# A change to a kernel

A Trainium2 kernel in Tile for eight cores. Each change is traced through the code before it is run; then its result is given, and at the end why.

## The inputs

From the reference program:

~~~python
kernel_name = 'mk_seq_postln_d1_jaxref_r8_a51fd0'
~~~

The reference program's inputs, by name, type and shape, before any split over the cores:

~~~text
L0_attn_x: bfloat16 [4, 1024, 128]
L0_attn_w_aq: bfloat16 [128, 8, 128]
L0_attn_w_ak: bfloat16 [128, 8, 128]
L0_attn_w_av: bfloat16 [128, 8, 128]
L0_attn_w_ao: bfloat16 [8, 128, 128]
L0_ffn_w1_w: bfloat16 [512, 128]
L0_ffn_w1_s: bfloat16 [512]
L0_ffn_w2_w: bfloat16 [512, 128]
L0_ffn_w2_s: bfloat16 [512]
L0_ffn_h1_w: bfloat16 [512, 512]
L0_ffn_h1_s: bfloat16 [512]
L0_ffn_h2_w: bfloat16 [512, 512]
L0_ffn_h2_s: bfloat16 [512]
L0_ffn_w3_w: bfloat16 [128, 512]
L0_ffn_w3_s: bfloat16 [128]
~~~

## The kernel

This version passes the check below.

~~~python
import numpy as np
import ml_dtypes
from contextlib import ExitStack
import concourse.bass as bass
from concourse import mybir
from concourse.libnrt import (
    PhysicalAddress,
    get_dma_mask_from_physical,
    logical_to_physical_core_id,
)
F32 = mybir.dt.float32
BF16 = mybir.dt.bfloat16
ACT = mybir.ActivationFunctionType
ALU = mybir.AluOpType
ENG = mybir.EngineType
NH = 4
T = 1024
EPS = 1e-5
ALL = ("core_a", "core_b", "hbm")
CHUNKS = {"W": (0, 4), "U": (4, 2), "V": (6, 2)}
def input_shard_spec():
    spec = {
        "L0_attn_x": (("core_a", "core_b"), None, None),
        "L0_attn_w_aq": (None, "hbm", None),
        "L0_attn_w_ak": (None, "hbm", None),
        "L0_attn_w_av": (None, "hbm", None),
        "L0_attn_w_ao": ("hbm", None, None),
    }
    for n in ("w1", "w2", "h1", "h2", "w3"):
        spec[f"L0_ffn_{n}_w"] = (ALL, None)
        spec[f"L0_ffn_{n}_s"] = (ALL,)
    return spec
def _tables():
    pos = np.arange(T, dtype=np.float64)
    freq = np.power(10000.0, -np.arange(64, dtype=np.float64) / 64)
    ang = freq[:, None] * pos[None, :]
    cos = np.cos(ang)
    sin = np.sin(ang)
    tab = np.zeros((128, 2, 2, 512), np.float64)
    for half in range(2):
        for row in (0, 64):
            tab[row : row + 64, half, 0] = cos[:, half * 512 : half * 512 + 512]
            tab[row : row + 64, half, 1] = sin[:, half * 512 : half * 512 + 512]
    pair = np.zeros((128, 2, 128))
    for r in range(8):
        for a in range(16):
            pair[r * 16 + a, 0, (r // 2) * 16 + a] = 1
            pair[r * 16 + a, 1, 64 + (r // 2) * 16 + a] = 1
    small = np.concatenate([np.eye(128), pair.reshape(128, 256)], axis=1)
    bf = ml_dtypes.bfloat16
    return np.ascontiguousarray(tab.reshape(128, 2048)).astype(bf), small.astype(bf)
def _score_tiles(q0, nq):
    tiles = []
    cur, width = [], 0
    off = [(J, max(0, J + 1 - q0)) for J in range(q0 + nq - 1)]
    for J, i0 in sorted(off, key=lambda p: p[1]):
        w = (nq - i0) * 128
        for t in tiles:
            if t[1] + w <= 512:
                t[0].append((J, i0, nq - i0, t[1]))
                t[1] += w
                break
        else:
            tiles.append([[(J, i0, nq - i0, 0)], w])
    diag = [(q0 + i, i, 1, i * 128) for i in range(nq)]
    if nq * 128 + tiles[-1][1] <= 512:
        short = tiles.pop()
        tiles.append([diag + [(J, i0, n, c + nq * 128) for J, i0, n, c in short[0]], nq * 128 + short[1]])
    else:
        tiles.append([diag, nq * 128])
    return tiles[-1:] + tiles[:-1]
def kernel(tc, ins, outs):
    nc = tc.nc
    out = outs[0]
    x = ins["L0_attn_x"]
    tab_np, small_np = _tables()
    tab_d = nc.inline_tensor(tab_np, name="rope_tab")
    small_d = nc.inline_tensor(small_np, name="small_tab")
    V, G = nc.vector, nc.gpsimd
    es = ExitStack()
    with es:
        const = es.enter_context(tc.tile_pool(name="const", bufs=1))
        work = es.enter_context(tc.tile_pool(name="work", bufs=2))
        dram = es.enter_context(tc.tile_pool(name="dram", bufs=1, space=bass.MemoryType.DRAM))
        ps_s = es.enter_context(tc.tile_pool(name="ps_s", bufs=2, space=bass.MemoryType.PSUM))
        ps_r = es.enter_context(tc.tile_pool(name="ps_r", bufs=4, space=bass.MemoryType.PSUM))
        rx, snd, fin, gat = {}, {}, {}, {}
        for c, (q0, nq) in CHUNKS.items():
            rx[c] = const.tile([128, nq, 128], BF16, name=f"rx{c}")
            snd[c] = const.tile([128, nq, 128], BF16, name=f"snd{c}")
            fin[c] = const.tile([128, nq // 2, 128], BF16, name=f"fin{c}")
            gat[c] = dram.tile([4, nq * 128, 128], BF16, name=f"gat{c}")
        wmine = const.tile([128, 704], BF16, name="wmine")
        wall = const.tile([128, 8, 704], BF16, name="wall")
        cc = es.enter_context(
            tc.collective(
                replica_groups=[list(range(8))],
                shared_outs=[*(t[:] for t in rx.values()), *(t[:] for t in gat.values()), wall[:]],
                sems=7,
            )
        )
        sem_rx = dict(zip("WUV", cc.sems[0:3]))
        sem_gat = dict(zip("WUV", cc.sems[3:6]))
        sem_w = cc.sems[6]
        small = const.tile([128, 384], BF16, name="small")
        tab = const.tile([128, 2, 2, 512], BF16, name="tab")
        xn = const.tile([128, 8, 128], BF16, name="xn")
        wq = const.tile([128, 512], BF16, name="wq")
        wk = const.tile([128, 512], BF16, name="wk")
        wv = const.tile([128, 512], BF16, name="wv")
        wo = const.tile([128, 4, 128], BF16, name="wo")
        w12 = const.tile([128, 128], BF16, name="w12")
        h12 = const.tile([128, 512], BF16, name="h12")
        w3n = const.tile([16, 512], BF16, name="w3n")
        s12 = const.tile([128, 1], BF16, name="s12")
        sh12 = const.tile([128, 1], BF16, name="sh12")
        s3 = const.tile([16, 1], BF16, name="s3")
        ident = small[:, 0:128]
        xr = x[0].rearrange("(k p) m -> p k m", p=128)
        col = lambda n: ins[f"L0_ffn_{n}_s"][:].rearrange("(p o) -> p o", o=1)
        nc.sync.dma_start(out=xn[:, 0:4], in_=xr[:, 0:4])
        nc.scalar.dma_start(out=small[:, 0:128], in_=small_d[:, 0:128])
        nc.scalar.dma_start(out=wk[:], in_=ins["L0_attn_w_ak"][:].rearrange("m h d -> m (h d)"))
        nc.sync.dma_start(out=wq[:], in_=ins["L0_attn_w_aq"][:].rearrange("m h d -> m (h d)"))
        nc.sync.dma_start(out=tab[:, 0], in_=tab_d[:, 0:1024])
        nc.sync.dma_start(out=wv[:], in_=ins["L0_attn_w_av"][:].rearrange("m h d -> m (h d)"))
        nc.sync.dma_start(out=wo[:], in_=ins["L0_attn_w_ao"][:].rearrange("h d m -> d h m"))
        nc.sync.dma_start(out=xn[:, 4:8], in_=xr[:, 4:8])
        nc.sync.dma_start(out=tab[:, 1], in_=tab_d[:, 1024:2048])
        nc.sync.dma_start(out=h12[0:64], in_=ins["L0_ffn_h1_w"][:])
        nc.sync.dma_start(out=h12[64:128], in_=ins["L0_ffn_h2_w"][:])
        nc.sync.dma_start(out=w12[0:64], in_=ins["L0_ffn_w1_w"][:])
        nc.sync.dma_start(out=w12[64:128], in_=ins["L0_ffn_w2_w"][:])
        nc.sync.dma_start(out=w3n[:], in_=ins["L0_ffn_w3_w"][:])
        nc.sync.dma_start(out=small[:, 128:384], in_=small_d[:, 128:384])
        warm = const.tile([128, 512], BF16, name="warm")
        V.memset(warm[:], 0.0)
        warm_f = const.tile([128, 1], F32, name="warm_f")
        nc.scalar.activation(out=warm_f[:], in_=warm[:, 0:1], func=ACT.Exp)
        mhalf = const.tile([128, 2, 1], F32, name="mhalf")
        G.memset(mhalf[:], -0.5)
        vp = const.tile([128, 8, 4, 130], BF16, name="vp")
        G.memset(vp[:, :, :, 128:130], 1.0)
        with nc.allow_non_contiguous_dma(reason="small scale vectors"):
            G.dma_start(out=s12[0:64], in_=col("w1"))
            G.dma_start(out=s12[64:128], in_=col("w2"))
            G.dma_start(out=sh12[0:64], in_=col("h1"))
            G.dma_start(out=sh12[64:128], in_=col("h2"))
            G.dma_start(out=s3[:], in_=col("w3"))
        def warmup(n):
            pt = ps_s.tile([128, 1024], F32, name="pwarm", tag="s")
            for _ in range(n):
                nc.tensor.matmul(pt[:, 0:512], lhsT=warm[:, 0:128], rhs=warm[:], start=True, stop=True)
        xT = const.tile([128, 1024], BF16, name="xT")
        rot = {
            kind: [const.tile([128, 2, 1024], BF16, name=f"{kind}r{p}") for p in range(2)] for kind in "qk"
        }
        wraw = {"q": wq, "k": wk}
        wvT = const.tile([128, 512], BF16, name="wvT")
        wvo = const.tile([128, 512], BF16, name="wvo")
        def evac(eng, out, in_):
            if eng is V:
                V.tensor_copy(out, in_)
            else:
                nc.scalar.copy(out=out, in_=in_)
        def xpose(hf, eng):
            pt = ps_r.tile([128, 512], BF16, name="pt", tag="r")
            for k in range(4):
                nc.tensor.transpose(pt[:, k * 128 : k * 128 + 128], xn[:, hf * 4 + k, :], ident)
            evac(eng, xT[:, hf * 512 : hf * 512 + 512], pt[:])
        def rope(kind, p, hf, eng=None, eng2=None):
            rhs = xT[:, hf * 512 : hf * 512 + 512]
            ab = work.tile([128, 2, 512], BF16, name="ab", bufs=3)
            t = work.tile([128, 2, 2, 512], BF16, name="ropet", bufs=3)
            def part(eo):
                def go():
                    pr = ps_r.tile([128, 512], F32, name="pr", tag="r")
                    for hh in range(2):
                        c = (2 * p + hh) * 128 + eo * 64
                        nc.tensor.matmul(
                            pr[hh * 64 : hh * 64 + 64, :], lhsT=wraw[kind][:, c : c + 64], rhs=rhs, start=True, stop=True
                        )
                    evac(eng if eo == 0 else eng2, ab[:, eo, :], pr[:])
                    V.tensor_tensor(
                        out=t[:, eo],
                        in0=ab[:, eo, :].rearrange("p (o n) -> p o n", o=1).to_broadcast([128, 2, 512]),
                        in1=tab[:, hf],
                        op=ALU.mult,
                    )
                    if eo == 1:
                        dst = rot[kind][p]
                        c = slice(hf * 512, hf * 512 + 512)
                        V.tensor_tensor(out=dst[:, 0, c], in0=t[:, 0, 0], in1=t[:, 1, 1], op=ALU.subtract)
                        G.tensor_tensor(out=dst[:, 1, c], in0=t[:, 1, 0], in1=t[:, 0, 1], op=ALU.add)
                return go
            return [part(0), part(1)]
        def vprep():
            pt = ps_r.tile([128, 512], BF16, name="pt", tag="r")
            for h in range(4):
                nc.tensor.transpose(pt[:, h * 128 : h * 128 + 128], wv[:, h * 128 : h * 128 + 128], ident)
            nc.scalar.copy(out=wvT[:], in_=pt[:])
        def vprep2():
            pw = ps_r.tile([128, 512], F32, name="pw", tag="r")
            for h in range(4):
                nc.tensor.matmul(
                    pw[:, h * 128 : h * 128 + 128], lhsT=wvT[:, h * 128 : h * 128 + 128], rhs=wo[:, h, :], start=True, stop=True
                )
            nc.scalar.copy(out=wvo[:], in_=pw[:])
        def vproj(k, eng=None):
            def go():
                pv_ = ps_r.tile([128, 512], F32, name="pvp", tag="r")
                nc.tensor.matmul(pv_[:], lhsT=xT[:, k * 128 : k * 128 + 128], rhs=wvo[:], start=True, stop=True)
                evac(eng, vp[:, k, :, 0:128], pv_[:].rearrange("p (h d) -> p h d", h=4))
            return go
        w12s = const.tile([128, 128], BF16, name="w12s")
        h12s = const.tile([128, 512], BF16, name="h12s")
        w3s = const.tile([16, 512], BF16, name="w3s")
        def wscale():
            V.tensor_scalar(out=w12s[:], in0=w12[:], scalar1=s12[:], scalar2=None, op0=ALU.mult)
            for dst, src, sc in ((h12s, h12, sh12), (w3s, w3n, s3)):
                V.tensor_scalar(
                    out=dst[:].rearrange("p (k R j) -> p k R j", k=4, R=8),
                    in0=src[:].rearrange("p (R k j) -> p k R j", k=4, R=8),
                    scalar1=sc[:],
                    scalar2=None,
                    op0=ALU.mult,
                )
        def wpose():
            pt = ps_r.tile([128, 704], BF16, name="ptw", tag="r")
            nc.tensor.transpose(pt[:, 0:128], w12s[:], ident)
            for k in range(4):
                nc.tensor.transpose(pt[:, 128 + k * 128 : 256 + k * 128], h12s[:, k * 128 : k * 128 + 128], ident)
            for k in range(4):
                nc.tensor.transpose(pt[:, 640 + k * 16 : 656 + k * 16], w3s[:, k * 128 : k * 128 + 128], small[0:16, 0:16])
            V.tensor_copy(wmine[:].rearrange("p (j n) -> p n j", j=16), pt[:].rearrange("p (n j) -> p n j", j=16))
            inc = cc.remote_dma_broadcast_einops(wall[:], wmine[:], remote_sem=sem_w, repeat="R p n -> S p R n")
            cc.wait_inc(sem_w, inc, acquire=[wall[:]])
        wallv = wall[:].rearrange("p R (j n) -> p n (R j)", j=16)
        def w_l1(which, c):
            return wallv[:, which * 4 + c, :]
        def w_h(which, k, c):
            return wallv[:, 8 + k * 8 + which * 4 + c, :]
        def w_o(k):
            return wallv[:, 40 + k, :]
        acc = {c: const.tile([128, nq, 128], F32, name=f"acc{c}") for c, (q0, nq) in CHUNKS.items()}
        def attn(c, p):
            q0, nq = CHUNKS[c]
            tiles = _score_tiles(q0, nq)
            P = work.tile([128, 4, 2, 512], BF16, name="P", bufs=2)
            qr, kr = rot["q"][p], rot["k"][p]
            where = {}
            spieces = []
            for n, (items, width) in enumerate(tiles):
                for J, i0, ni, o in items:
                    for i in range(ni):
                        where[J, i0 + i] = (n, o + i * 128)
                def score(n=n, items=items, width=width):
                    ps = ps_s.tile([128, 2, 512], F32, name="ps", tag="s")
                    for J, i0, ni, o in items:
                        for eo in range(2):
                            for hh in range(2):
                                rows = slice(hh * 64, hh * 64 + 64)
                                qc = (q0 + i0) * 128
                                nc.tensor.matmul(
                                    ps[:, hh, o : o + ni * 128],
                                    lhsT=kr[rows, eo, J * 128 : J * 128 + 128],
                                    rhs=qr[rows, eo, qc : qc + ni * 128],
                                    start=(eo == 0),
                                    stop=(eo == 1),
                                )
                    nc.scalar.activation(
                        out=P[:, n, :, 0:width], in_=ps[:, :, 0:width], func=ACT.Exp, scale=1.0 / 128
                    )
                    if n == 0:
                        dg = P[:, n, :, 0 : nq * 128].rearrange("p h (b i) -> p h b i", i=128)
                        G.affine_select(
                            out=dg,
                            in_=dg,
                            pattern=[[0, 2], [0, nq], [1, 128]],
                            compare_op=ALU.is_ge,
                            fill=0.0,
                            base=0,
                            channel_multiplier=-1,
                        )
                spieces.append(score)
            def pvpart(hh, i0):
                def go():
                    pv = ps_r.tile([128, 2, 256], F32, name="pv", tag="r")
                    h = 2 * p + hh
                    for s in range(2):
                        last = q0 + i0 + s
                        for J in range(last + 1):
                            n, o = where[J, i0 + s]
                            nc.tensor.matmul(
                                pv[:, s, 0:129],
                                lhsT=P[:, n, hh, o : o + 128],
                                rhs=vp[:, J, h, 0:129],
                                start=(J == 0),
                                stop=(J == last),
                            )
                    rinv = work.tile([128, 2, 1], F32, name="rinv")
                    V.reciprocal(rinv[:], pv[:, :, 128:129])
                    tmp = work.tile([128, 2, 128], F32, name="tmp", bufs=3)
                    V.tensor_tensor(
                        out=tmp[:], in0=pv[:, :, 0:128], in1=rinv[:].to_broadcast([128, 2, 128]), op=ALU.mult
                    )
                    ac = acc[c][:, i0 : i0 + 2, :]
                    if h == 0:
                        V.scalar_tensor_tensor(
                            out=ac, in0=xn[:, q0 + i0 : q0 + i0 + 2, :], scalar=0.5, in1=tmp[:], op0=ALU.mult, op1=ALU.add
                        )
                    elif h == 3:
                        V.tensor_tensor(out=snd[c][:, i0 : i0 + 2, :], in0=ac, in1=tmp[:], op=ALU.add)
                    else:
                        G.tensor_tensor(out=ac, in0=ac, in1=tmp[:], op=ALU.add)
                return go
            return spieces, [pvpart(hh, i0) for hh in range(2) for i0 in range(0, nq, 2)]
        def a2a(c):
            inc = cc.remote_dma_broadcast_einops(
                rx[c][:], snd[c][:], remote_sem=sem_rx[c], rearrange="R (S a) k m -> S (R a) k m"
            )
            cc.wait_inc(sem_rx[c], inc, acquire=[rx[c][:]])
        def layernorm(src, dst, nt):
            st = work.tile([128, 2, 6], F32, name="st")
            mv = work.tile([128, 2, 2], F32, name="mv")
            for t in range(nt):
                V.bn_stats(out=st[:, t, :], in_=src[:, t, :])
                V.bn_aggr(out=mv[:, t, :], in_=st[:, t, :])
            ve = work.tile([128, 2, 1], F32, name="ve")
            V.tensor_scalar(out=ve[:, 0:nt], in0=mv[:, 0:nt, 1:2], scalar1=EPS, scalar2=None, op0=ALU.add)
            rstd = work.tile([128, 2, 1], F32, name="rstd")
            G.tensor_tensor(out=rstd[:, 0:nt], in0=ve[:, 0:nt], in1=mhalf[:, 0:nt], op=ALU.pow)
            for t in range(nt):
                V.tensor_scalar(
                    out=dst[:, t, :], in0=src[:, t, :], scalar1=mv[:, t, 0:1], scalar2=rstd[:, t, :], op0=ALU.subtract, op1=ALU.mult
                )
        def ffn(c):
            q0, nq = CHUNKS[c]
            nt = nq // 2
            N = nt * 128
            S = {}
            def f_in():
                p1 = ps_r.tile([128, nt, 128], F32, name="p1", tag="r")
                rv = rx[c][:].rearrange("p (t o) m -> p t o m", o=2)
                for o in range(2):
                    nc.tensor.matmul(
                        p1[:], lhsT=small[:, 128 + o * 128 : 256 + o * 128], rhs=rv[:, :, o, :], start=(o == 0), stop=(o == 1)
                    )
                S["y"] = work.tile([128, nt, 128], BF16, name=f"y{c}")
                layernorm(p1, S["y"], nt)
            def f_t():
                pt = ps_r.tile([128, N], BF16, name="pt", tag="r")
                for t in range(nt):
                    nc.tensor.transpose(pt[:, t * 128 : t * 128 + 128], S["y"][:, t, :], ident)
                S["yT"] = work.tile([128, N], BF16, name=f"yT{c}")
                V.tensor_copy(S["yT"][:], pt[:])
                S["h"] = work.tile([128, 4, N], BF16, name=f"h0{c}")
            kk = 4 // nt
            parts = 2 if c == "V" else 1
            step = kk // parts
            def f_l1(k0):
                def go():
                    ab = ps_s.tile([128, 2, kk, N], F32, name="pab", tag="s")
                    for h in range(parts):
                        for which in range(2):
                            for k in range(h * step, h * step + step):
                                nc.tensor.matmul(
                                    ab[:, which, k, :], lhsT=w_l1(which, k0 + k), rhs=S["yT"][:], start=True, stop=True
                                )
                    for h in range(parts):
                        ks = slice(h * step, h * step + step)
                        th = work.tile([128, step, N], F32, name=f"th{step}")
                        nc.scalar.activation(out=th[:], in_=ab[:, 0, ks], func=ACT.Tanh, scale=0.5)
                        V.scalar_tensor_tensor(out=th[:], in0=th[:], scalar=1.0, in1=ab[:, 0, ks], op0=ALU.add, op1=ALU.mult)
                        V.scalar_tensor_tensor(
                            out=S["h"][:, k0 + h * step : k0 + h * step + step, :],
                            in0=th[:],
                            scalar=0.5,
                            in1=ab[:, 1, ks],
                            op0=ALU.mult,
                            op1=ALU.mult,
                        )
                return go
            def f_h(which):
                def go():
                    ph = ps_s.tile([128, 4, N], F32, name="ph", tag="s")
                    hn = work.tile([128, 4, N], BF16, name=f"h{which + 1}{c}")
                    w = 4 // parts
                    def first(o, k):
                        return k == 0 and (parts == 1 or o == 0)
                    def end(o, k):
                        return k == 3 and (parts == 1 or o == 3)
                    for kh in range(parts):
                        for o in range(4):
                            for k in range(kh * w, kh * w + w):
                                nc.tensor.matmul(
                                    ph[:, o, :], lhsT=w_h(which, k, o), rhs=S["h"][:, k, :], start=first(o, k), stop=end(o, k)
                                )
                    for oh in range(parts):
                        os_ = slice(oh * w, oh * w + w)
                        nc.scalar.activation(out=hn[:, os_], in_=ph[:, os_], func=ACT.Gelu)
                    S["h"] = hn
                return go
            def f_out():
                po = ps_r.tile([128, nt, 128], F32, name="po", tag="r")
                for t in range(nt):
                    for k in range(4):
                        nc.tensor.matmul(
                            po[:, t, :], lhsT=S["h"][:, k, t * 128 : t * 128 + 128], rhs=w_o(k), start=(k == 0), stop=(k == 3)
                        )
                z = work.tile([128, nt, 128], F32, name=f"z{c}")
                V.tensor_tensor(out=z[:], in0=po[:], in1=S["y"][:], op=ALU.add)
                layernorm(z, fin[c], nt)
                gather(c)
            return [f_in, f_t, *[f_l1(k0) for k0 in range(0, 4, kk)], f_h(0), f_h(1), f_out]
        def gather(c):
            q0, nq = CHUNKS[c]
            nt = nq // 2
            sem = sem_gat[c]
            for arm in tc.SwitchCoreId([ENG.Pool, ENG.SP]):
                r = arm.logical % 8
                dst_phys = logical_to_physical_core_id(arm.logical - r, arm.node_id_4, trn_type="TRN2")
                pa = PhysicalAddress.from_phys(dst_phys, node_id=arm.node_id_4)
                mask = get_dma_mask_from_physical(arm.pa.phys, dst_phys)
                dv = gat[c][:].rearrange("b (t o c a) m -> c o b a t m", t=nt, o=2, c=8, a=16)[r]
                cc.remote_dma(
                    dv, fin[c][:], remote_sem=sem, pid=pa.pnc, routing_id=pa.rid, dma_engine_mask=mask
                )
                if r == 0:
                    total = 0
                    for rr in range(8):
                        sp = logical_to_physical_core_id(arm.logical + rr, arm.node_id_4, trn_type="TRN2")
                        total += bin(get_dma_mask_from_physical(sp, dst_phys)).count("1")
                    cc.wait_inc(sem, total, acquire=[gat[c][:]])
                    ov = out[:, q0 * 128 : (q0 + nq) * 128, :].rearrange("b (s r) m -> s b (r m)", s=16)
                    iv = gat[c][:].rearrange("b (s r) m -> s b (r m)", s=16)
                    nc.sync.dma_start(out=ov, in_=iv)
        def mix(main, *fillers):
            fill = [f for fs in fillers for f in fs]
            n = len(main)
            done = 0
            for i, m in enumerate(main):
                m()
                want = (len(fill) * (i + 1)) // n
                while done < want:
                    fill[done]()
                    done += 1
        def run(*fs):
            for f in fs:
                f()
        warmup(6)
        xpose(0, None)
        ropes = {(k, p, hf): rope(k, p, hf, None, V if p else None) for hf in range(2) for p in range(2) for k in "kq"}
        (sw0, pw0), (sw1, pw1) = attn("W", 0), attn("W", 1)
        (su0, pu0), (su1, pu1) = attn("U", 0), attn("U", 1)
        (sv0, pv0), (sv1, pv1) = attn("V", 0), attn("V", 1)
        fw, fu, fv = ffn("W"), ffn("U"), ffn("V")
        vps = [vproj(k, (None, V)[k in (5, 7)]) for k in range(8)]
        R = ropes
        run(*R["k", 0, 0], *R["q", 0, 0])
        xpose(1, None)
        vprep()
        run(*R["k", 0, 1])
        vprep2()
        run(R["q", 0, 1][0], sw0[0], R["q", 0, 1][1], vps[0], sw0[1], vps[1], sw0[2], vps[2], vps[3])
        run(R["k", 1, 0][0], su0[0], pw0[0], R["k", 1, 0][1], vps[4], su0[1], pw0[1], R["q", 1, 0][0], su0[2])
        run(R["q", 1, 0][1], vps[5], pw0[2], pw0[3], sw1[0], pu0[0], R["k", 1, 1][0], sw1[1], pu0[1], R["k", 1, 1][1])
        run(sw1[2], sv0[0], vps[6], pw1[0], R["q", 1, 1][0], sv0[1], pw1[1], R["q", 1, 1][1], vps[7], pw1[2], sv0[2], pw1[3])
        a2a("W")
        run(sv0[3], pv0[0], su1[0], wscale, wpose, su1[1], pv0[1], su1[2])
        with tc.manual_schedule(engines={ENG.PE}):
            run(sv1[0], fw[0], pu1[0], sv1[1], pu1[1], sv1[2], fw[1])
            a2a("U")
            run(sv1[3], fw[2], pv1[0], fw[3])
            with tc.high_priority():
                run(pv1[1])
                a2a("V")
            run(fu[0], fw[4], fu[1], fu[2])
            with tc.high_priority():
                fv[0]()
            run(fw[5])
            with tc.high_priority():
                run(*fv[1:3])
            run(fu[3], fw[6])
            with tc.high_priority():
                run(fv[3])
            run(fu[4])
            with tc.high_priority():
                run(fv[4])
            run(fu[5])
            with tc.high_priority():
                run(fv[5])
~~~

## The check

Each version is built for the chip and then run in the instruction-level simulator with its race detector on. The run must end, and the outputs must be finite and agree with the reference within bounds. A version can fail by a data race, a semaphore race, a deadlock, NaN or inf, wrong values, a read of memory that it has not written, or a refusal by the build. The simulator fills memory that was never written with NaN and refuses most reads of bytes that still belong to an earlier tile. Tile gives a tile its slot at its first write; tiles of one tag take their slots in the order in which the code first writes them, while other ready work may be reordered; a deadlock over slots is found when the kernel is built.

## Change 1, to the kernel above

~~~diff
--- before.py
+++ after.py
@@ -88,20 +88,21 @@
         for c, (q0, nq) in CHUNKS.items():
             rx[c] = const.tile([128, nq, 128], BF16, name=f"rx{c}")
             snd[c] = const.tile([128, nq, 128], BF16, name=f"snd{c}")
-            fin[c] = const.tile([128, nq // 2, 128], BF16, name=f"fin{c}")
-            gat[c] = dram.tile([4, nq * 128, 128], BF16, name=f"gat{c}")
+        for g in range(2):
+            fin[g] = const.tile([128, 2, 128], BF16, name=f"fin{g}")
+            gat[g] = dram.tile([4, 512, 128], BF16, name=f"gat{g}")
         wmine = const.tile([128, 704], BF16, name="wmine")
         wall = const.tile([128, 8, 704], BF16, name="wall")
         cc = es.enter_context(
             tc.collective(
                 replica_groups=[list(range(8))],
                 shared_outs=[*(t[:] for t in rx.values()), *(t[:] for t in gat.values()), wall[:]],
-                sems=7,
+                sems=6,
             )
         )
         sem_rx = dict(zip("WUV", cc.sems[0:3]))
-        sem_gat = dict(zip("WUV", cc.sems[3:6]))
-        sem_w = cc.sems[6]
+        sem_gat = cc.sems[3:5]
+        sem_w = cc.sems[5]
         small = const.tile([128, 384], BF16, name="small")
         tab = const.tile([128, 2, 2, 512], BF16, name="tab")
         xn = const.tile([128, 8, 128], BF16, name="xn")
@@ -119,9 +120,9 @@
         xr = x[0].rearrange("(k p) m -> p k m", p=128)
         col = lambda n: ins[f"L0_ffn_{n}_s"][:].rearrange("(p o) -> p o", o=1)
         nc.sync.dma_start(out=xn[:, 0:4], in_=xr[:, 0:4])
-        nc.scalar.dma_start(out=small[:, 0:128], in_=small_d[:, 0:128])
         nc.scalar.dma_start(out=wk[:], in_=ins["L0_attn_w_ak"][:].rearrange("m h d -> m (h d)"))
-        nc.sync.dma_start(out=wq[:], in_=ins["L0_attn_w_aq"][:].rearrange("m h d -> m (h d)"))
+        nc.sync.dma_start(out=small[:, 0:128], in_=small_d[:, 0:128])
+        nc.scalar.dma_start(out=wq[:], in_=ins["L0_attn_w_aq"][:].rearrange("m h d -> m (h d)"))
         nc.sync.dma_start(out=tab[:, 0], in_=tab_d[:, 0:1024])
         nc.sync.dma_start(out=wv[:], in_=ins["L0_attn_w_av"][:].rearrange("m h d -> m (h d)"))
         nc.sync.dma_start(out=wo[:], in_=ins["L0_attn_w_ao"][:].rearrange("h d m -> d h m"))
@@ -155,7 +156,11 @@
         rot = {
             kind: [const.tile([128, 2, 1024], BF16, name=f"{kind}r{p}") for p in range(2)] for kind in "qk"
         }
-        wraw = {"q": wq, "k": wk}
+        weo = {kind: const.tile([128, 2, 2, 2, 64], BF16, name=f"weo{kind}") for kind in "kq"}
+        for kind, raw in (("k", wk), ("q", wq)):
+            w5 = raw[:].rearrange("m (p hh eo d) -> m p eo hh d", p=2, hh=2, eo=2)
+            for p in range(2):
+                V.tensor_copy(weo[kind][:, p], w5[:, p])
         wvT = const.tile([128, 512], BF16, name="wvT")
         wvo = const.tile([128, 512], BF16, name="wvo")
         def evac(eng, out, in_):
@@ -175,11 +180,9 @@
             def part(eo):
                 def go():
                     pr = ps_r.tile([128, 512], F32, name="pr", tag="r")
-                    for hh in range(2):
-                        c = (2 * p + hh) * 128 + eo * 64
-                        nc.tensor.matmul(
-                            pr[hh * 64 : hh * 64 + 64, :], lhsT=wraw[kind][:, c : c + 64], rhs=rhs, start=True, stop=True
-                        )
+                    nc.tensor.matmul(
+                        pr[:], lhsT=weo[kind][:, p, eo].rearrange("m a d -> m (a d)"), rhs=rhs, start=True, stop=True
+                    )
                     evac(eng if eo == 0 else eng2, ab[:, eo, :], pr[:])
                     V.tensor_tensor(
                         out=t[:, eo],
@@ -371,13 +374,16 @@
                         ks = slice(h * step, h * step + step)
                         th = work.tile([128, step, N], F32, name=f"th{step}")
                         nc.scalar.activation(out=th[:], in_=ab[:, 0, ks], func=ACT.Tanh, scale=0.5)
-                        V.scalar_tensor_tensor(out=th[:], in0=th[:], scalar=1.0, in1=ab[:, 0, ks], op0=ALU.add, op1=ALU.mult)
+                        u = work.tile([128, step, N], F32, name=f"u{step}")
+                        V.scalar_tensor_tensor(
+                            out=u[:], in0=ab[:, 0, ks], scalar=0.5, in1=ab[:, 1, ks], op0=ALU.mult, op1=ALU.mult
+                        )
                         V.scalar_tensor_tensor(
                             out=S["h"][:, k0 + h * step : k0 + h * step + step, :],
                             in0=th[:],
-                            scalar=0.5,
-                            in1=ab[:, 1, ks],
-                            op0=ALU.mult,
+                            scalar=1.0,
+                            in1=u[:],
+                            op0=ALU.add,
                             op1=ALU.mult,
                         )
                 return go
@@ -410,41 +416,34 @@
                         )
                 z = work.tile([128, nt, 128], F32, name=f"z{c}")
                 V.tensor_tensor(out=z[:], in0=po[:], in1=S["y"][:], op=ALU.add)
-                layernorm(z, fin[c], nt)
-                gather(c)
+                if c == "W":
+                    layernorm(z, fin[0], nt)
+                    gather(0)
+                else:
+                    layernorm(z, fin[1][:, "UV".index(c) : "UV".index(c) + 1, :], 1)
+                    if c == "V":
+                        gather(1)
             return [f_in, f_t, *[f_l1(k0) for k0 in range(0, 4, kk)], f_h(0), f_h(1), f_out]
-        def gather(c):
-            q0, nq = CHUNKS[c]
-            nt = nq // 2
-            sem = sem_gat[c]
+        def gather(g):
+            sem = sem_gat[g]
             for arm in tc.SwitchCoreId([ENG.Pool, ENG.SP]):
                 r = arm.logical % 8
                 dst_phys = logical_to_physical_core_id(arm.logical - r, arm.node_id_4, trn_type="TRN2")
                 pa = PhysicalAddress.from_phys(dst_phys, node_id=arm.node_id_4)
                 mask = get_dma_mask_from_physical(arm.pa.phys, dst_phys)
-                dv = gat[c][:].rearrange("b (t o c a) m -> c o b a t m", t=nt, o=2, c=8, a=16)[r]
+                dv = gat[g][:].rearrange("b (t o c a) m -> c o b a t m", t=2, o=2, c=8, a=16)[r]
                 cc.remote_dma(
-                    dv, fin[c][:], remote_sem=sem, pid=pa.pnc, routing_id=pa.rid, dma_engine_mask=mask
+                    dv, fin[g][:], remote_sem=sem, pid=pa.pnc, routing_id=pa.rid, dma_engine_mask=mask
                 )
                 if r == 0:
                     total = 0
                     for rr in range(8):
                         sp = logical_to_physical_core_id(arm.logical + rr, arm.node_id_4, trn_type="TRN2")
                         total += bin(get_dma_mask_from_physical(sp, dst_phys)).count("1")
-                    cc.wait_inc(sem, total, acquire=[gat[c][:]])
-                    ov = out[:, q0 * 128 : (q0 + nq) * 128, :].rearrange("b (s r) m -> s b (r m)", s=16)
-                    iv = gat[c][:].rearrange("b (s r) m -> s b (r m)", s=16)
+                    cc.wait_inc(sem, total, acquire=[gat[g][:]])
+                    ov = out[:, g * 512 : g * 512 + 512, :].rearrange("b (s r) m -> s b (r m)", s=16)
+                    iv = gat[g][:].rearrange("b (s r) m -> s b (r m)", s=16)
                     nc.sync.dma_start(out=ov, in_=iv)
-        def mix(main, *fillers):
-            fill = [f for fs in fillers for f in fs]
-            n = len(main)
-            done = 0
-            for i, m in enumerate(main):
-                m()
-                want = (len(fill) * (i + 1)) // n
-                while done < want:
-                    fill[done]()
-                    done += 1
         def run(*fs):
             for f in fs:
                 f()
@@ -469,24 +468,21 @@
         a2a("W")
         run(sv0[3], pv0[0], su1[0], wscale, wpose, su1[1], pv0[1], su1[2])
         with tc.manual_schedule(engines={ENG.PE}):
-            run(sv1[0], fw[0], pu1[0], sv1[1], pu1[1], sv1[2], fw[1])
+            run(sv1[0], pu1[0], fw[0], sv1[1], pu1[1])
             a2a("U")
-            run(sv1[3], fw[2], pv1[0], fw[3])
+            run(sv1[2], fw[1], pv1[0], fw[2], sv1[3], fw[3], fu[0])
             with tc.high_priority():
                 run(pv1[1])
                 a2a("V")
-            run(fu[0], fw[4], fu[1], fu[2])
+            run(fw[4], fu[1], fu[2])
             with tc.high_priority():
                 fv[0]()
             run(fw[5])
             with tc.high_priority():
                 run(*fv[1:3])
-            run(fu[3], fw[6])
+            run(fu[3], fw[6], fu[4])
             with tc.high_priority():
                 run(fv[3])
-            run(fu[4])
-            with tc.high_priority():
-                run(fv[4])
             run(fu[5])
             with tc.high_priority():
-                run(fv[5])
+                run(*fv[4:6])
~~~

### Trace

1. Hunks in order.
   - `fin`/`gat` are regrouped into two, each `[128, 2, 128]` and `[4, 512, 128]`. `sems` goes 7 to 6, and `sem_gat` becomes a slice of two.
   - The loads of `small[:, 0:128]` and `wq` swap queues.
   - New const tiles `weok`, `weoq` are filled by `V.tensor_copy`, and rope's two matmuls per part become one.
   - `f_l1` gets a new work tile `u{step}`, and its two `scalar_tensor_tensor` instructions are rewired.
   - `f_out`/`gather` work per group, and U and V share `fin[1]`.
   - `mix` is removed.
   - The tail schedule is reordered: `pu1[0]`, `sv1[2]`, `fw[1]`, `sv1[3]`, `pv1[0]`, `fu[0]`, `fu[4]` and `fv[4]` move.

2. Semaphores. The uses are `cc.sems[0:3]`, `[3:5]` and `[5]`, six in all, which matches `sems=6`. `gather(0)` runs only for W and `gather(1)` only for V, so each gather semaphore sees eight senders once and one `wait_inc(sem, total)`. No second DMA feeds either one, so no increment can stand in for another.

3. Does the shared group place rows correctly? `f_in` puts token `t*256 + o*128 + c*16 + a` of a chunk on partition `(o, b, a)`, index `t`. U has nt=1, so its tokens are 512 + o*128 + c*16 + a. In `gat[1]` with t=0 the row is o*128 + c*16 + a, and `out[:, 512:1024]` adds 512. V starts at 768 and uses t=1, row 256 + o*128 + c*16 + a, which also fits. `"UV".index(c)` gives 0 and 1. The lists for U and V have six entries, `[5]` being `f_out`. `fu[5]` is traced before `fv[4:6]`, so both halves of `fin[1]` are written before `gather(1)` sends them. The layout closes.

4. Loads. `xpose(0)` reads `ident` and `xn`, both from tracked DMAs. Swapping queues changes only the issue. `wk` and `wq` are loaded before the `weo` copies are traced.

5. `weo`. The raw column is (2p+hh)*128 + eo*64 + d, and `"m (p hh eo d) -> m p eo hh d"` with d=64 reads exactly that. `weo[kind][:, p, eo]` is contiguous over (hh, d), 128 columns, so `lhsT` is [128, 128] and output row hh*64+d equals the old row. For p=1, eo=1, hh=0, d=0 the raw column is 320, and the old `c` is (2)*128+64 = 320. The output is 512 fp32, one bank. One `start=True` matmul writes all four quadrants. This is sound, and the growth is 2 KiB.

6. Space. `u2` and `u4` hold 2 KiB each with two buffers, so 8 KiB more. The large items (rot 16 KiB, P 16 KiB, ropet 12 KiB, wall 11 KiB, vp 8 KiB, the h tiles about 24 KiB) leave the total well under 208 KiB.

7. Algebra in `f_l1`. The old result is (th+1)*a * 0.5 * b. The new one is u = (a*0.5)*b and (th+1)*u, which is equal. The operands of the new instruction are `in0=ab[:, 0, ks]` and `in1=ab[:, 1, ks]`, and `ab` comes from `ps_s`, so both tensor inputs lie in PSUM. The Trainium skill's PSUM page says a VectorE instruction may take at most one tensor input from PSUM, and that with two the second reads as zeros with no error. On that reading u = 0 and h = 0, and the FFN contributes nothing to `z`. This is a real fault on the chip. Whether the builder refuses it or the simulator models it is not on the printed lines.

8. Schedule: does every PV piece follow its score pieces? `_score_tiles(6, 2)` for V runs as follows.
   - `off` has J=0..5 with i0=0 and w=256, and J=6 with i0=1 and w=128.
   - First fit gives [J0,J1] 512, [J2,J3] 512, [J4,J5] 512, [J6] 128.
   - The diagonal needs 256, and 256+128 = 384 ≤ 512, so it joins the last tile.
   - `tiles[-1:] + tiles[:-1]` gives n=0 diagonal+J6, n=1 J0,J1, n=2 J2,J3, n=3 J4,J5.

   So `sv1` has four pieces, and `sv1[3]` alone writes `P[:, 3, :, 0:512]`.

9. The new order is `run(sv1[2], fw[1], pv1[0], fw[2], sv1[3], fw[3], fu[0])`. `pv1[0]` is hh=0, i0=0. For s=0, last=6, J runs over 0..6:
   - J=0 uses (1, 0).
   - J=3 uses (2, 256).
   - J=4 uses `where[4, 0]` = (3, 0).
   - J=5 uses (3, 256).

   For s=1, J=4 uses (3, 128). The matmul's `lhsT=P[:, n, hh, o : o + 128]` therefore reads `P[:, 3, 0, 0:512]` before the code that writes it. `where` is filled when `attn` is called, so Python raises no error. Dependencies follow traced order, so `sv1[3]` becomes a later write that waits for this read, and PE is under `manual_schedule` as well. The old line ran `sv1[3]` before `pv1[0]`.

10. What do those bytes hold? Tag P has two slots. First writes go W0, U0, W1, V0, U1, V1. W1 reuses W0's slot, V0 reuses U0's, U1 reuses W1's and V1 reuses V0's. The V1 tile has n=0,1,2 written by `sv1[0..2]`, while n=3 still holds V0's exponentials from `sv0[3]`. The simulator refuses this read, a plain matmul's, of bytes that belong to an earlier tile. No schedule avoids this.

11. Is the same true of other pieces? U: `_score_tiles(4, 2)` gives J=0..3 at 256 each, two full tiles, and J=4 with the diagonal, so three pieces. `su1[0..2]` all run before `pu1[0]`. `pv1[1]` follows `sv1[3]`. Only `pv1[0]` is early.

12. Cycles. P for V1 needs V0 released, and `pv0[0]` and `pv0[1]` are already traced. `fu[0]` follows `a2a("U")`, and every core sends U before needing it. `pv1[1]` before `a2a("V")` is kept, and `fv[0]` follows it. The `ps_s` tiles (two slots) and `ps_r` tiles (four) are each evacuated by their own piece. No deadlock is seen. `mix` was unused.

13. Weighing. Two faults stand. `pv1[0]` reads stale P columns on every schedule, and it comes before `fw[2]`, the first `f_l1` with two PSUM inputs, on the PE. The two-PSUM operand would be met first only if the build refuses it, and the PSUM page describes silent zeros rather than a refusal. The forecast is a read of another tile's data in the P slot, with a build refusal as the second possibility.

Verdict before the run: it reads memory that it has not written, or goes out of bounds (chance of passing: 3 in 100).

### Result

The version was refused by the build.

~~~text
AssertionError: scalar_tensor_tensor: in0 and in1 cannot both be in PSUM; an instruction reads at most one non-scalar input from PSUM (copy one to SBUF first)
~~~

## Trying a fix

Step 7 found it: `in0=ab[:, 0, ks]` and `in1=ab[:, 1, ks]` of `scalar_tensor_tensor` are the message's two PSUM inputs. One factor must reach SBUF first; halving `ab[:, 0, ks]` into `u` does so. Steps 9 and 10's separate fault, `pv1[0]` before `sv1[3]`, is mended too.

~~~diff
--- before.py
+++ after.py
@@ -376,7 +376,6 @@
                         nc.scalar.activation(out=th[:], in_=ab[:, 0, ks], func=ACT.Tanh, scale=0.5)
                         u = work.tile([128, step, N], F32, name=f"u{step}")
-                        V.scalar_tensor_tensor(
-                            out=u[:], in0=ab[:, 0, ks], scalar=0.5, in1=ab[:, 1, ks], op0=ALU.mult, op1=ALU.mult
-                        )
+                        V.tensor_scalar(out=u[:], in0=ab[:, 0, ks], scalar1=0.5, scalar2=None, op0=ALU.mult)
+                        V.tensor_tensor(out=u[:], in0=u[:], in1=ab[:, 1, ks], op=ALU.mult)
                         V.scalar_tensor_tensor(
                             out=S["h"][:, k0 + h * step : k0 + h * step + step, :],
@@ -471,5 +470,5 @@
             run(sv1[0], pu1[0], fw[0], sv1[1], pu1[1])
             a2a("U")
-            run(sv1[2], fw[1], pv1[0], fw[2], sv1[3], fw[3], fu[0])
+            run(sv1[2], fw[1], sv1[3], pv1[0], fw[2], fw[3], fu[0])
             with tc.high_priority():
                 run(pv1[1])
~~~

Each of the two new instructions reads one PSUM tensor, and `u` still holds 0.5 times the product, independent of `th`. `sv1[3]` now fills `P[:, 3]` before `pv1[0]` reads it. No tile is added, so the space total stays. The reordered tail could still hide a slot deadlock or a race at the shared `gather(1)`, but every `ps_s` and `ps_r` tile is evacuated by its own piece, so a pass is likely. Chance of passing: 88 in 100.

The patched version passed the check.

The run confirms that the build accepts the two instructions and that outputs agree; the patched version was not run on a chip. The patch cures the fault and keeps the value of `u` independent of `th`, for one more VectorE instruction. Halving `ab[:, 1, ks]` would serve too. The move of `sv1[3]` was not tested alone. "every `ps_s` and `ps_r` tile is evacuated by its own piece" is false: nothing reads `pwarm`.

## Why change 1 failed

The deciding rule, which the builder asserts and the Trainium skill's PSUM page states for VectorE, is that at most one tensor input may lie in PSUM. An immediate such as `scalar=0.5` does not count. Before the change each of the two instructions took `in0=th[:]`, a tile of the SBUF pool `work`, so only its `in1` lay in PSUM and the product of the two halves was never formed directly.

On a chip. The build refuses this version, so no program exists and nothing reaches a chip.

The trace in hindsight. Step 7 found the exact instruction and the rule. Step 13 then ranked it second, because "the PSUM page describes silent zeros rather than a refusal". That sentence tells what the chip does when given such an instruction. It does not say that a builder lets it through, and step 7 had itself left that open. The check's own list of failures includes "a refusal by the build", so that outcome was possible from the start. Step 13 also compared the places of `pv1[0]` and `fw[2]` in PE order. This refusal comes while the code is traced, before any simulated read, so that comparison decides nothing between these two faults. Step 12 is false where it says that the `ps_s` tiles are each evacuated by their own piece: `warmup` writes `pwarm` and nothing reads it. That did not bear on the result.

Steps 8 to 10 hold on the printed code: `pv1[0]` reads `P[:, 3, 0, 0:512]` before `sv1[3]` writes it. No run shows what the checker would say of it, since the refusal came first and the patched version runs `sv1[3]` before `pv1[0]`.

To carry over. When a rewrite of elementwise VectorE algebra pairs operands anew, note the pool of every tensor input and look for two from PSUM. An operand rule that the build can check outranks any fault that needs the simulator to run.
